# A change to a kernel

A Trainium2 kernel in raw Bass. Each change is traced through the code before it is run; then its result is given, and at the end why.

## The inputs

From the reference program:

~~~python
kernel_name = 'mk_flamingo_gated_d1_seqx_r4_68bb3c'
~~~

The reference program's inputs, by name, type and shape:

~~~text
x: float32 [16, 112, 512]
ctx_512: float32 [16, 375, 128]
g_xattn: float32 [1]
g_ffn: float32 [1]
L0_xattn_Wq: float32 [2048, 512]
L0_xattn_w_kc_q: float32 [16, 128, 384]
L0_xattn_w_kc_kv: float32 [16, 128, 128]
L0_xattn_W_qr: float32 [16, 384, 64]
L0_xattn_W_kr: float32 [16, 128, 64]
L0_xattn_Wo: float32 [512, 2048]
L0_ffn_gate_w: float32 [64, 512]
L0_ffn_gu_w: float32 [64, 256, 512]
L0_ffn_dp_w: float32 [64, 512, 128]
L0_ffn_sh_gate_w: float32 [128, 512]
L0_ffn_sh_up_w: float32 [128, 512]
L0_ffn_sh_down_w: float32 [512, 128]
L0_ffn_sh_gate1_w: float32 [1, 512]
~~~

## The kernel

This version passes the check below. Parts that the changes do not touch are left out, as marked.

~~~python
from contextlib import ExitStack
import numpy as np
import concourse.bass as bass
from concourse import mybir
F32 = mybir.dt.float32
F32R = mybir.dt.float32r
I32 = mybir.dt.int32
U32 = mybir.dt.uint32
ALU = mybir.AluOpType
ACT = mybir.ActivationFunctionType
AX_X = mybir.AxisListType.X
B, S, C = 16, 112, 512
L, D = 375, 128
H, K, Q, R = 16, 128, 384, 64
E, I, TOP = 64, 128, 8
EPS = 1e-5
P = 128
CJ = C // P
QC = 3
QW = Q // QC
QH = Q // 2
PERM = np.concatenate([np.arange(QW), QH + np.arange(QW), np.arange(QW, QH), QH + np.arange(QW, QH)])
LJ, LP = 3, L // 3
GB = 4
NG = B // GB
GT = GB * S
ROWS = H * S
RT = ROWS // P
TR = 96
MT = 3
CAP = TR * MT
ROUNDS = -(-(B * S - CAP) // TR)
STATIC = E * CAP
ENTRIES = STATIC + E * ROUNDS * TR
RING = 4
ROUND = 1.5 * 2 ** 23
def rope_tables(length, dim):
    inv = (1.0 / np.float32(10000.0) ** (np.arange(0, dim, 2, dtype=np.float32) / np.float32(dim))).astype(np.float32)
    f = (np.arange(length, dtype=np.float32)[:, None] * inv[None, :]).astype(np.float32)
    sin = np.repeat(np.sin(f), 2, axis=-1).astype(np.float32)
    cos = np.repeat(np.cos(f), 2, axis=-1).astype(np.float32)
    return sin, cos
def shape_constants():
    sq, cq = rope_tables(S, Q)
    sk, ck = rope_tables(L, D)
    sr = np.concatenate([-sq[:, :QH], sq[:, QH:]], axis=1)
    skn = np.concatenate([-sk[:, :D // 2], sk[:, D // 2:]], axis=1)
    cq, sr = cq[:, PERM], sr[:, PERM]
    sr[:, 2 * QW:] = np.concatenate([sr[:, -QW // 2:], sr[:, 2 * QW:-QW // 2]], axis=1)
    qt = lambda a: np.ascontiguousarray(a.T.reshape(QC, QW, S).transpose(1, 0, 2))
    lt = lambda a: np.ascontiguousarray(a.reshape(LJ, LP, D).transpose(1, 0, 2))
    tri = np.triu(np.ones((S, S), np.float32), 1)
    return {
        "c_cos_q": qt(cq), "c_sin_q": qt(sr), "c_cos_k": lt(ck), "c_sin_k": lt(skn),
        "c_ident": np.eye(P, dtype=np.float32),
        "c_before": tri,
        "c_ones": np.ones((S, P), np.float32),
        "c_expert": np.tile(np.arange(E, dtype=np.float32), (S, 1)),
        "c_token": np.ascontiguousarray(np.arange(B * S, dtype=np.float32).reshape(B, S).T),
        "c_minus_half": np.full((P, 1), -0.5, np.float32),
        "c_table": np.stack([B * S + np.arange(ENTRIES, dtype=np.float32) % CAP,
                             np.zeros(ENTRIES, np.float32)], axis=1),
        "c_expert_entries": np.tile(np.arange(E, dtype=np.float32) * CAP, (S, 1)),
        "c_expert_behind": np.tile(STATIC - CAP + np.arange(E, dtype=np.float32) * (ROUNDS * TR - CAP), (S, 1)),
        "c_pad_rows": np.zeros((CAP, C), np.float32),
    }
NQ = NG * H
NBK = -(-RT // 4)
TB = 4
TURN_LAG, ATTEND_LAG = 4, 2
ALL_LAGS = TURN_LAG + ATTEND_LAG + 1
HALF = GB // 2 * RT + ALL_LAGS
PASSES = [tuple(range(g * GB, (g + 1) * GB)) for g in range(NG - 1)] + [(B - 4, B - 3), (B - 2, B - 1)]
STEPS = ("norm", "turn", "router", "choose", "rank", "place", "shared", "scatter low", "scatter high")
SLOTS = (0, 1, 3, 4, 6, 7, 8, 9, 11)
NR = 24
R_LOGIT, R_VALUE, R_SHARED, R_MASK, R_SHIFT, R_RANKED, R_POS = 1, 2, 3, 7, 9, 15, 21
NF, NO, NX, NW, NV, NP = 6, 4, 8, 2, 4, 4
NE = 3
NXG = RING * CAP // P
NY = 2 * MT
GT_P, GT_R = STATIC // P, STATIC // TR
def between(g, slot):
    if g == 0:
        return []
    return [(step, (g - 1) * GB + i) for i in range(GB) for at, step in zip(SLOTS, STEPS) if 8 * i + at == slot]
LATE = {HALF + 2 + n * 3 // 2: (STEPS[n % len(STEPS)], B - GB + n // len(STEPS)) for n in range(2 * len(STEPS))}
B1, B2 = B - 2, B - 1
END = ([(s, B1, 6) for s in STEPS[:3]] + [(s, B2, 5) for s in STEPS[:2]] + [(s, B1, 6) for s in STEPS[3:7]]
       + [("router in", B2, 5)] + [(s, B1, 6) for s in STEPS[7:]] + [("router out", B2, 5)]
       + [(s, B2, 5) for s in STEPS[3:]])
ROPES = 7
def rope_done(m):
    return ROPES * (m // QC) + (2, 4, 7)[m % QC]
def scaled_by(n):
    if n % 2 == 0:
        return "act"
    g, t = n // (GB * RT), n % (GB * RT) + 2
    return "dve" if g == NG - 1 and HALF <= t else "pool"
SCALED = {}
for _n in range(B * RT):
    SCALED[_n] = scaled_by(_n), sum(scaled_by(m) == scaled_by(_n) for m in range(_n + 1))
def block_end(blk):
    return min(TB * blk + TB - 1, RT - 1)
def attend_at(t):
    i = t - TURN_LAG - ATTEND_LAG
    if not 0 <= i < GB * RT:
        return None
    b, tile = divmod(i, RT)
    return (b, tile // TB) if tile % TB == TB - 1 or tile == RT - 1 else None
def first_tile(x):
    return -(-x * CAP // P)
def tiles_for(x):
    return range(first_tile(x), first_tile(x + 1))
def build(nc, a, out):
    with ExitStack() as ctx:
        def kept(name, shape, dt=F32):
            return ctx.enter_context(nc.sbuf_tensor(name, shape, dt))
        def sem(name):
            return ctx.enter_context(nc.semaphore(name))
        bank = [ctx.enter_context(nc.psum_tensor(f"bank{i}", [P, 512], F32)) for i in range(8)]
        m_dram = nc.dram_tensor("m_dram", [H, QW, QC * D], F32).ap()
        wq_dram = nc.dram_tensor("wq_dram", [H, 2, P, CJ, K], F32).ap()
        wcq_dram = nc.dram_tensor("wcq_dram", [H, 2, K, Q], F32).ap()
        v_dram = nc.dram_tensor("v_dram", [H, D, C], F32).ap()
        xn2_dram = nc.dram_tensor("xn2_dram", [B * S + CAP, C], F32).ap()
        table = nc.dram_tensor("table", [ENTRIES, 2], F32).ap()
        cos_q = kept("cos_q", [QW, QC, S])
        sin_q = kept("sin_q", [QW, QC, S])
        cos_k = kept("cos_k", [LP, LJ, D])
        sin_k = kept("sin_k", [LP, LJ, D])
        ident = kept("ident", [P, P])
        before = kept("before", [S, S])
        ones = kept("ones", [S, P])
        expert = kept("expert", [S, E])
        token = kept("token", [S, B])
# ... lines 137 to 142 left out
        shared_out = kept("shared_out", [I, C])
        count = kept("count", [S, E])
        rounds = kept("rounds", [1, 1], I32)
        att_ctx = ExitStack()
        def sb(name, shape, dt=F32):
            return att_ctx.enter_context(nc.sbuf_tensor(name, shape, dt))
# ... lines 149 to 170 left out
        left = sb("left", [S, E])
        mask = sb("mask", [S, E])
        rank_sb = sb("rank_sb", [S, E])
        behind = sb("behind", [S, E])
# ... lines 175 to 185 left out
        with ExitStack() as turn_ctx:
            def turn_sb(name, shape, dt=F32):
                return turn_ctx.enter_context(nc.sbuf_tensor(name, shape, dt))
# ... lines 189 to 193 left out
        with ExitStack() as fold:
            def fsb(name, shape, dt=F32):
                return fold.enter_context(nc.sbuf_tensor(name, shape, dt))
# ... lines 197 to 201 left out
        q_t = [sb(f"q_t{p}", [D, GB, H, S], F32R) for p in "hl"]
        def q_rows(part, b, at, width):
            return q_t[part][:, b % GB, :, :].rearrange("d h s -> d (h s)")[:, at:at + width]
        att_ctx.close()
        w_gu = [kept(f"w_gu{i}", [P, CJ, 2 * I]) for i in range(NE)]
# ... lines 207 to 251 left out
        s_v_hi, s_v_lo, s_o, s_x2 = sem("s_v_hi"), sem("s_v_lo"), sem("s_o"), sem("s_x2_made")
        s_x2tr, s_x2t, s_sh, s_sh_a, s_route = sem("s_x2tr"), sem("s_x2t"), sem("s_sh"), sem("s_sh_a"), sem("s_route")
        s_xn2_st = sem("s_xn2_st")
        s_base_st = [sem(f"s_base_st{i}") for i in range(NX)]
# ... lines 256 to 269 left out
        def wait_attention_over(eng):
            eng.wait_ge(s_route, NR * B)
            eng.wait_ge(s_tab[0], 16 * TOP * (B // 2))
            eng.wait_ge(s_tab[1], 16 * TOP * (B // 2))
            eng.wait_ge(s_xn2_st, 16 * B)
            for i in range(NX):
                eng.wait_ge(s_base_st[i], 16 * (B // NX))
        def wait_adds_over(eng):
            eng.wait_ge(s_rounds, 5)
            for i in range(NY):
                eng.wait_ge(s_add[i], 16 * (E * MT // NY))
        def take(eng, name, value=1):
            eng.wait_ge(lp[name], value)
            eng.sem_clear(lp[name])
        def behind_loop(eng, body):
            n = eng.value_load(rounds[0:1, 0:1], min_val=0, max_val=ROUNDS)
            with eng.If(n > 0):
                with eng.Fori(0, n) as r:
                    with eng.Fori(0, E) as x:
                        body(eng, r, x)
        def sync(sp):
            sp.dma_start(ident[:], a["c_ident"]).then_inc(s_first, 16)
            sp.dma_start(minus_half[:], a["c_minus_half"]).then_inc(s_first, 16)
            def load_x(b):
                if b >= NX:
                    sp.wait_ge(s_base_st[b % NX], 16 * (b // NX))
                sp.dma_start(x_sb[b % NX][:], a["x"][b * S:(b + 1) * S, :]).then_inc(s_x[b % NX], 16)
            def load_wq(n):
                if n < H:
                    if n >= NW:
                        sp.wait_ge(s_wq_lo, n - NW + 1)
                    sp.dma_start(wq[n % NW][:], a["w_q"][n]).then_inc(s_wq_ld[n % NW], 16)
            def load_wcq(n):
                if n < H:
                    if n >= NW:
                        sp.wait_ge(s_wcq_lo, n - NW + 1)
                    sp.dma_start(wcq[n % NW][:], a["w_cq"][n]).then_inc(s_wcq_ld[n % NW], 16)
            def store_wq(n):
                if n < H:
                    sp.wait_ge(s_wq_hi, n + 1)
                    sp.wait_ge(s_wq_lo, n + 1)
                    for p in range(2):
                        sp.dma_start(wq_dram[n, p], wq_s[n % 2][p][:].bitcast(F32)).then_inc(s_wq_st[n % 2], 16)
            def store_wcq(n):
                if n < H:
                    sp.wait_ge(s_wcq_hi, n + 1)
                    sp.wait_ge(s_wcq_lo, n + 1)
                    for p in range(2):
                        sp.dma_start(wcq_dram[n, p], wcq_s[n % 2][p][:].bitcast(F32)).then_inc(s_wcq_st[n % 2], 16)
            def reload_wq(n):
                if H <= n < NQ:
                    sp.wait_ge(s_qp, n - 1)
                    if n == H:
                        for i in range(2):
                            sp.wait_ge(s_wq_st[i], 32 * H // 2)
                    for p in range(2):
                        sp.dma_start(wq_s[n % 2][p][:].bitcast(F32), wq_dram[n % H, p]).then_inc(s_wq_in[n % 2], 16)
            def reload_wcq(n):
                if H <= n < NQ:
                    sp.wait_ge(s_ql, QC * (n - 1))
                    if n == H:
                        for i in range(2):
                            sp.wait_ge(s_wcq_st[i], 32 * H // 2)
                    for p in range(2):
                        sp.dma_start(wcq_s[n % 2][p][:].bitcast(F32), wcq_dram[n % H, p]).then_inc(s_wcq_in[n % 2], 16)
            def load_mw(n):
                if n < NQ:
                    h = n % H
                    if n >= NW:
                        sp.wait_ge(s_qd, n - NW + 1)
                    sp.wait_ge(s_st[h % NF], 16 * (h // NF + 1))
                    sp.dma_start(m_w[n % NW][:], m_dram[h].rearrange("p (c d) -> p c d", d=D)).then_inc(s_mw_ld[n % NW], 16)
            def load_v(n):
                if n < len(PASSES) * H:
                    slot = H + n % H
                    if n >= NV:
                        sp.wait_ge(s_v_lo, n - NV + 1)
                    sp.wait_ge(s_st[slot % NF], 16 * (slot // NF + 1))
                    sp.dma_start(v_raw[n % NV][:], v_dram[n % H]).then_inc(s_vl[n % NV], 16)
            def load_wo(h):
                if h >= NO:
                    sp.wait_ge(s_fold, H + h - NO + 1)
                sp.dma_start(wo[:, h % NO, :], a["w_o"][h]).then_inc(s_wo[h % NO], 16)
            def load_context(b):
                if b:
                    sp.wait_ge(s_krope, 6 * (b - 1) + 3)
                sp.dma_start(kv_raw[:], a["ctx"][b].rearrange("(j p) d -> p j d", p=LP)).then_inc(s_kv, 16)
            def finish(step, b):
                if step == "norm":
                    sp.wait_ge(s_nm2, b + 1)
                    sp.dma_start(xn2_dram[b * S:(b + 1) * S, :], xn2[:]).then_inc(s_xn2_st, 16)
                if step == "shared":
                    sp.wait_ge(s_route, NR * (b + 1))
                    sp.dma_start(out[b * S:(b + 1) * S, :], x_sb[b % NX][:]).then_inc(s_base_st[b % NX], 16)
            for b in range(GB):
# ... lines 365 to 388 left out
            sp.dma_start(gates[:, 1:2], a["g_ffn"].partition_broadcast(P)).then_inc(s_late, 16)
            for dst, src in ((before, "c_before"), (ones, "c_ones"), (expert, "c_expert"), (token, "c_token"),
                             (expert_entries, "c_expert_entries"), (expert_behind, "c_expert_behind"),
                             (token_w, "token_w"), (shared_out, "shared_out")):
# ... lines 393 to 396 left out
            def passes(p):
                for h in range(H):
                    load_v(p * H + h + NV)
# ... lines 400 to 429 left out
            def load_expert(x):
                if x >= NE:
                    sp.wait_ge(s_ws_v, 2 * (x - NE + 1))
                sp.dma_start(w_gu[x % NE][:], a["w_gu"][x]).then_inc(s_ew[x % NE], 16)
                sp.dma_start(w_dp[x % NE][:], a["w_dp"][x]).then_inc(s_ew[x % NE], 16)
# ... lines 435 to 451 left out
            def body(eng, r, x):
                tile = STATIC // TR + x * ROUNDS + r
                eng.dma_start(w_gu[0][:], a["w_gu"][bass.ds(x, 1)].rearrange("one p j i -> p (one j) i"))\
                   .then_inc(lp["load"], 16)
                eng.dma_start(w_dp[0][:], a["w_dp"][bass.ds(x, 1)].rearrange("one i c -> i (one c)"))\
                   .then_inc(lp["load"], 16)
                eng.dma_start(l_entry[:], table.rearrange("(n m) w -> m n w", m=TR)[:, bass.ds(tile, 1), :]
                              .rearrange("m one w -> m (one w)")).then_inc(lp["load"], 16)
                take(eng, "stored")
            behind_loop(sp, body)
        def tensor(pe):
            def products(out_ap, weights, moving, first, last):
                (wh, wl), (mh, ml) = weights, moving
                pe.matmul(out_ap, wh, mh, start=first, stop=False)
                pe.matmul(out_ap, wh, ml, start=False, stop=False)
                return pe.matmul(out_ap, wl, mh, start=False, stop=last)
            def turn_x(b):
                pe.wait_ge(s_nm1, b + 1)
                if 0 < b < GB:
                    pe.wait_ge(s_xlow, b)
                if b >= GB:
                    pe.wait_ge(s_kt_lo, b - GB + 1)
                    if b % GB == 0 and b > GB:
                        pe.wait_ge(s_route, NR * (b - GB))
                for j in range(CJ):
                    m = pe.transpose(bank[7][:, j * S:(j + 1) * S], xn1[b % 2][:, j * P:(j + 1) * P], ident[0:S, 0:S])
                m.then_inc(s_xt, 1)
            def turn_context(b):
                pe.wait_ge(s_krope, 6 * (b + 1))
                if b == 0:
                    pe.wait_ge(s_fold_v, H)
                elif b + GB - 1 < B:
                    pe.wait_ge(s_xlow, b + GB)
                elif b == B - GB + 1:
                    pe.wait_ge(s_route, NR * (B - GB))
                elif b == B - 1:
                    pe.wait_ge(s_x2t, B - GB + 1)
                else:
# ... lines 490 to 513 left out
            def latent(g, h):
# ... lines 515 to 524 left out
                for c in range(QC):
# ... lines 526 to 528 left out
                    products(bank[1 + m % 4][0:QW, 0:GT], [w[:, c * QW:(c + 1) * QW] for w in wcq_s[n % 2]],
                             [x[:] for x in q_hk[h % 2]], True, True).then_inc(s_ql, 1)
            def to_context(g, h):
                n = g * H + h
                pe.wait_ge(s_mw_ld[n % NW], 16 * (n // NW + 1))
                if h:
                    pe.wait_ge(s_qd_lo, n)
                for c in range(QC):
                    pe.wait_ge(s_radd, QC * n + c + 1)
                    m = pe.matmul(bank[5][:, 0:GT], m_w[n % NW][:, c, :], q_rope[h % 2][:, c, :],
                                  start=(c == 0), stop=(c == QC - 1))
                m.then_inc(s_qd, 1)
            def score_tile(g, b, t):
                n = b * RT + t
                if t == 0:
                    pe.wait_ge(s_kt_lo, b + 1)
                    if b % GB == 0:
                        pe.wait_ge(s_qd_lo, (g + 1) * H)
                if n >= 3:
                    pe.wait_ge(s_exp, n - 2)
                products(bank[n % 3][:, 0:L + 1], [q_rows(p, b, t * P, P) for p in range(2)],
                         [k[:] for k in kv_t[b % 2]], True, True).then_inc(s_score, 1)
            def turn_tile(b, t):
                n = b * RT + t
                bk = 3 + n % 2
                who, value = SCALED[n]
                pe.wait_ge(s_scaled[who], value)
                if n >= 2:
                    pe.wait_ge(s_pt_lo, n - 1)
                if n == (B - GB) * RT + HALF - TURN_LAG:
                    pe.wait_ge(s_x2, B - GB + 1)
                for j in range(LJ):
                    m = pe.transpose(bank[bk][0:LP, j * P:(j + 1) * P], prob[n % NP][:, j * LP:(j + 1) * LP], ident[:])
                m.then_inc(s_pt, 1)
            def attend(g, b, blk):
                n, width = b * NBK + blk, min(TB, RT - TB * blk) * P
                bk = 5 + n % 2
                pe.wait_ge(s_pt_lo, b * RT + block_end(blk) + 1)
                if n >= 2:
                    pe.wait_ge(s_ctx_lo, n - 1)
                if b % GB == 0 and blk == 0 and g:
                    pe.wait_ge(s_route, NR * g * GB)
                if n == (B - 2) * NBK:
                    pe.wait_ge(s_x2, B - 2)
                for j in range(LJ):
                    m = products(bank[bk][:, 0:width], [k[:, j, :] for k in kv_r[b % 2]],
                                 [p[:, j, 0:width] for p in prob_t[n % 2]], j == 0, j == LJ - 1)
                m.then_inc(s_ctx, 1)
            def project_out(p):
                batches = PASSES[p]
                pe.wait_ge(s_ctx_lo, NBK * (batches[-1] + 1))
                if p < NG - 1:
                    pe.wait_ge(s_pt_lo, RT * (batches[-1] + 1))
                    pe.wait_ge(s_kt_lo, batches[-1] + 2)
                    pe.wait_ge(s_xlow, batches[-1] + GB + 1)
                elif p == NG - 1:
                    pe.wait_ge(s_pt_lo, RT * batches[0] + HALF - TURN_LAG)
                else:
                    pe.wait_ge(s_route, NR * (B - 2))
                for h in range(H):
                    n = p * H + h
                    pe.wait_ge(s_v_lo, n + 1)
                    for b in batches:
                        m = products(bank[4 + b % GB][0:S, :], [q[:, b % GB, h, :] for q in q_t],
                                     [v[:] for v in v_w[n % 2]], h == 0, h == H - 1)
                    m.then_inc(s_o, 1)
            def router_in(b, bk):
                pe.wait_ge(s_x2t, b + 1)
                if b == B - GB:
                    pe.wait_ge(s_kt_lo, B)
                for j in range(CJ):
                    m = pe.matmul(bank[bk][0:S, 0:E + 1 + 2 * I], xn2_t[:, j, :], token_w[:, j, :],
                                  start=(j == 0), stop=(j == CJ - 1))
                m.then_inc(s_sh, 1)
            def finish(step, b, bk):
                if step == "turn":
                    pe.wait_ge(s_nm2, b + 1)
                    if b % GB == 0 and b < B - GB:
                        pe.wait_ge(s_x2, b + GB)
                    elif b == B - 2:
                        pe.wait_ge(s_x2, B)
                    elif b == B - GB:
                        pe.wait_ge(s_kt_lo, B - 1)
                    elif b < B - 1:
                        pe.wait_ge(s_route, NR * b)
                    else:
                        pe.wait_ge(s_x2t, b)
                    for j in range(CJ):
                        m = pe.transpose(bank[7][:, j * S:(j + 1) * S], xn2[:, j * P:(j + 1) * P], ident[0:S, 0:S])
                    m.then_inc(s_x2tr, 1)
                if step in ("router", "router in"):
                    router_in(b, bk)
                if step == "rank":
                    pe.wait_ge(s_route, NR * b + R_MASK)
                    if b == B - 2:
                        pe.wait_ge(s_x2t, B)
                    pe.matmul(bank[7][0:S, 0:E], before[:], mask[:], start=True, stop=False)
                    pe.matmul(bank[7][0:S, 0:E], ones[:, 0:S], count[:], start=False, stop=True).then_inc(s_sh, 1)
                if step == ("place" if bk == 7 else "rank"):
                    pe.wait_ge(s_route, NR * b + (R_RANKED if bk == 7 else R_SHARED))
                    pe.transpose(bank[bk][:, 0:S], sh_w[:], ident[0:S, 0:S]).then_inc(s_sh, 1)
                if step == "place":
                    pe.wait_ge(s_sh_a, 4 * (b + 1))
                    pe.matmul(bank[bk][0:S, :], sh_wt[:], shared_out[:], start=True, stop=True).then_inc(s_sh, 1)
            pe.wait_ge(s_first, 32)
            for b in range(GB):
                turn_x(b)
            pe.wait_ge(s_fold_qr, 32)
            for h in range(H):
                bk = h % 8
                if h >= 8:
                    if h % 2:
                        pe.wait_ge(s_fold_v, (h - 8) // 2 + 1)
                    else:
                        pe.wait_ge(s_fold_a, (h - 8) // 2 + 1)
                if h == 7:
                    pe.wait_ge(s_xlow, GB)
                for c in range(QC):
                    m = pe.matmul(bank[bk][0:QW, c * D:(c + 1) * D], wqr[:, h, c * QW:(c + 1) * QW], wkr[:, h, :],
                                  start=True, stop=True)
                m.then_inc(s_fold, 1)
            pe.wait_ge(s_fold_kv, 16)
            for h in range(H):
                bk = h % 8
                pe.wait_ge(s_wo[h % NO], 16 * (h // NO + 1))
                if h % 2:
                    pe.wait_ge(s_fold_v, (h + 8) // 2 + 1)
                else:
                    pe.wait_ge(s_fold_a, (h + 8) // 2 + 1)
                pe.matmul(bank[bk][:], wkv[:, h, :], wo[:, h % NO, :], start=True, stop=True).then_inc(s_fold, 1)
            turn_context(0)
            for g in range(NG):
                for h in range(H + 2):
                    if h < H:
                        project(g, h)
                    if 1 <= h <= H:
                        latent(g, h - 1)
                    for step, b in between(g, 2 * h):
                        finish(step, b, 6)
                    if h >= 2:
                        to_context(g, h - 2)
                    for step, b in between(g, 2 * h + 1):
                        finish(step, b, 6)
                if g == 0:
# ... lines 673 to 694 left out
            wait_attention_over(pe)
            pe.matmul(bank[7][0:S, 0:E], ones[:, 0:S], count[:], start=True, stop=True).then_inc(s_total, 1)
            pe.wait_ge(s_index, 32)
            n = GT_P // 2
# ... lines 699 to 707 left out
            def turn(x):
                for n in tiles_for(x):
                    bk = n % 3
                    pe.wait_ge(s_xg[n % NXG], 16 * (n // NXG + 1))
                    if n >= 3:
                        pe.wait_ge(s_et_v, n - 2)
                    for j in range(CJ):
                        m = pe.transpose(bank[bk][:, j * P:(j + 1) * P], x_g[n % NXG][:, j * P:(j + 1) * P], ident[:])
                    m.then_inc(s_et, 1)
            def inner(x):
                pe.wait_ge(s_ws_v, 2 * (x + 1))
                pe.wait_ge(s_et_v, first_tile(x + 1))
                if x:
                    pe.wait_ge(s_inner, 4 * (x - 1) + 2)
                for bk, at in ((3, 0), (4, I)):
                    for j in range(CJ):
                        m = products(bank[bk][:, 0:CAP], [w[:, j, at:at + I] for w in w_gu_s[x % 2]],
                                     [t[:, j, x % RING * CAP:(x % RING + 1) * CAP] for t in xg_t], j == 0, j == CJ - 1)
                m.then_inc(s_gu, 1)
            def down(x):
                pe.wait_ge(s_inner, 4 * (x + 1))
                if x == 0:
                    pe.wait_ge(s_index_v, 3)
                for i in range(MT):
                    n = x * MT + i
                    if x and i % 2:
                        pe.wait_ge(s_y_v, x)
                    elif x:
                        pe.wait_ge(s_y_a, 2 * (x - 1) + i // 2 + 1)
                    products(bank[5 + i][0:TR, :], [w[:, i * TR:(i + 1) * TR] for w in e_inner_s[x % 2]],
                             [w[:] for w in w_dp_s[x % 3]], True, True).then_inc(s_down, 1)
            turn(0)
            for x in range(E + 1):
# ... lines 741 to 747 left out
            def body(eng, r, x):
# ... lines 749 to 752 left out
                take(eng, "turned")
                for bk, at in ((2, 0), (3, I)):
                    for j in range(CJ):
                        m = eng.matmul(bank[bk][:, 0:TR], w_gu[0][:, j, at:at + I], l_xt[:, j, :],
                                       start=(j == 0), stop=(j == CJ - 1))
                m.then_inc(lp["gu"], 1)
                take(eng, "inner")
                eng.matmul(bank[6][0:TR, :], e_inner[0][:, 0:TR], w_dp[0][:], start=True, stop=True)\
                   .then_inc(lp["down"], 1)
            behind_loop(pe, body)
        def vector(dve):
            def stats_x(b):
                dve.wait_ge(s_x[b % NX], 16 * (b // NX + 1))
                if b > GB:
                    dve.wait_ge(s_nm1, b)
                st = ln_stats[min(b, GB)]
                dve.bn_stats(st[:, 0:6], x_sb[b % NX][:]).then_inc(s_bn1, 1)
                dve.wait_ge(s_bn1, 2 * b + 1)
                dve.bn_aggr(st[:, 6:8], st[:, 0:6]).then_inc(s_bn1, 1)
            def norm_x(b):
                st = ln_stats[min(b, GB)]
                if b >= 2:
                    dve.wait_ge(s_xt, b - 1)
                dve.wait_ge(s_rs1, 2 * (b + 1))
                dve.tensor_scalar(xn1[b % 2][:], x_sb[b % NX][:], st[:, 6:7], st[:, 0:1], ALU.subtract, ALU.mult)\
                   .then_inc(s_nm1, 1)
            def turn_x(b):
                dve.wait_ge(s_xhi, b + 1)
                dve.tensor_tensor(xn_t[1][:, :, b % GB, :], bank[7][:, 0:CJ * S].rearrange("p (j s) -> p j s", j=CJ),
                                  xn_t[0][:, :, b % GB, :], ALU.subtract).then_inc(s_xlow, 1)
# ... lines 783 to 801 left out
            def turn_context(b):
                high, low = kv_t[b % 2]
                dve.wait_ge(s_kt_hi, b + 1)
                dve.tensor_tensor(low[:, 0:L], bank[7][:, 0:L], high[:, 0:L], ALU.subtract).then_inc(s_kt_lo, 1)
            def project(n):
                high, low = q_hk[n % 2]
                dve.wait_ge(s_hk_hi, n + 1)
                dve.tensor_tensor(low[:], bank[0][:, 0:GT], high[:], ALU.subtract).then_inc(s_hk_lo, 1)
            def latent(n):
                rope, half = q_rope[n % 2], QW // 2
                for c in range(QC):
# ... lines 813 to 820 left out
                    dve.tensor_tensor(rope[:, c, :].rearrange("p (b s) -> p b s", b=GB), src,
                                      cos_q[:, c, :].unsqueeze(1).to_broadcast([QW, GB, S]), ALU.mult).then_inc(s_rope, 1)
                    for at, to, size in ((0, 0, QW),) if c < 2 else ((0, half, half), (half, 0, half)):
                        table = sin_q[at:at + size, other, :].unsqueeze(1).to_broadcast([size, GB, S])
                        dve.tensor_tensor(q_sin[to:to + size, other, :].rearrange("p (b s) -> p b s", b=GB),
                                          src[at:at + size], table, ALU.mult).then_inc(s_rope, 1)
            def to_context(n):
                h = n % H
                dve.wait_ge(s_qd_hi, n + 1)
                dve.tensor_tensor(q_t[1][:, :, h, :], bank[5][:, 0:GT].rearrange("p (b s) -> p b s", b=GB),
                                  q_t[0][:, :, h, :], ALU.subtract).then_inc(s_qd_lo, 1)
            def score_tile(n):
                i = n % NP
                dve.wait_ge(s_score, n + 1)
                if n >= NP:
                    dve.wait_ge(s_exp, n - NP + 1)
                dve.tensor_reduce(row_max[:, i:i + 1], bank[n % 3][:, 0:L], AX_X, ALU.max, negate=True).then_inc(s_max, 1)
            def reciprocals(n):
                i = n % NP
                dve.wait_ge(s_exp, n + 1)
                if n >= NP:
                    who, value = SCALED[n - NP]
                    dve.wait_ge(s_scaled[who], value)
                dve.reciprocal(row_inv[:, i:i + 1], row_sum[:, i:i + 1]).then_inc(s_inv, 1)
            def normalise(n):
                i = n % NP
                if SCALED[n][0] == "dve":
                    dve.wait_ge(s_inv, n + 1)
                    dve.tensor_scalar(prob[i][:], prob[i][:], row_inv[:, i:i + 1], None, ALU.mult)\
                       .then_inc(s_scaled["dve"], 1)
            def split_low(b, t):
                n = b * RT + t
                high, low = (p[:, :, (t % TB) * P:(t % TB + 1) * P] for p in prob_t[(b * NBK + t // TB) % 2])
                dve.wait_ge(s_pt_hi, n + 1)
                dve.tensor_tensor(low, bank[3 + n % 2][0:LP, 0:LJ * P].rearrange("p (j r) -> p j r", j=LJ), high,
                                  ALU.subtract).then_inc(s_pt_lo, 1)
            def keep_context(b, blk):
                n, width = b * NBK + blk, min(TB, RT - TB * blk) * P
                dve.wait_ge(s_ctx_hi, n + 1)
                dve.tensor_tensor(q_rows(1, b, blk * TB * P, width), bank[5 + n % 2][:, 0:width],
                                  q_rows(0, b, blk * TB * P, width), ALU.subtract).then_inc(s_ctx_lo, 1)
# ... lines 862 to 866 left out
                    dve.tensor_tensor(low[:], v_raw[n % NV][:], high[:], ALU.subtract).then_inc(s_v_lo, 1)
                for b in PASSES[p]:
                    x, st = x_sb[b % NX], ln_stats[b % GB]
                    dve.wait_ge(s_o, (p + 1) * H)
                    if b == 0:
                        dve.wait_ge(s_tanh, 1)
                    dve.scalar_tensor_tensor(x[:], bank[4 + b % GB][0:S, :], tanh_g[0:S, 0:1], x[:], ALU.mult, ALU.add)\
                       .then_inc(s_x2, 1)
                    dve.wait_ge(s_x2, b + 1)
                    if b >= GB:
                        dve.wait_ge(s_nm2, b - GB + 1)
                    dve.bn_stats(st[:, 0:6], x[:]).then_inc(s_bn2, 1)
                    dve.wait_ge(s_bn2, 2 * b + 1)
                    dve.bn_aggr(st[:, 6:8], st[:, 0:6]).then_inc(s_bn2, 1)
            def router_out(b, bk):
                at = NR * b
                gate, up = (bank[bk][0:S, E + 1 + i * I:E + 1 + (i + 1) * I] for i in range(2))
                dve.wait_ge(s_sh_a, 4 * b + 2)
                if b:
                    dve.wait_ge(s_route, at)
                dve.tensor_copy(logit[:], bank[bk][0:S, 0:E + 1]).then_inc(s_route, 1)
                dve.scalar_tensor_tensor(sh_v[:], sh_t[:], 1.0, gate, ALU.add, ALU.mult).then_inc(s_route, 1)
                dve.wait_ge(s_route, at + R_VALUE)
                dve.scalar_tensor_tensor(sh_w[:], sh_v[:], 0.5, up, ALU.mult, ALU.mult).then_inc(s_route, 1)
            def choose(b):
                at, lg = NR * b, logit[:, 0:E]
                dve.wait_ge(s_route, at + R_SHARED)
                dve.max(top[:], lg).then_inc(s_route, 1)
                dve.wait_ge(s_route, at + 4)
                dve.max_index(top_i[:], top[:], lg).then_inc(s_route, 1)
                dve.match_replace(out=left[:], in_to_replace=top[:], in_values=lg, imm_value=-3.4028235e38)\
                   .then_inc(s_route, 1)
                dve.wait_ge(s_route, at + 6)
                dve.tensor_tensor(mask[:], left[:], lg, ALU.not_equal).then_inc(s_route, 1)
                dve.tensor_copy(pair[:, 0, :], top_i[:]).then_inc(s_route, 1)
                dve.tensor_scalar(small[:, 3:4], top[:, 0:1], -1.0, None, ALU.mult).then_inc(s_route, 1)
                dve.wait_ge(s_sh_a, 4 * b + 3)
                dve.reciprocal(small[:, 5:6], small[:, 4:5]).then_inc(s_route, 1)
                dve.wait_ge(s_route, at + 10)
                dve.tensor_tensor(small[:, 6:7], small[:, 5:6], tanh_g[0:S, 1:2], ALU.mult).then_inc(s_route, 1)
                dve.wait_ge(s_route, at + 11)
                if b >= 2:
                    dve.wait_ge(s_tab[b % 2], 16 * TOP * (b // 2))
                dve.tensor_scalar(entry[b % 2][:, :, 1], pair[:, 1, :], small[:, 6:7], None, ALU.mult).then_inc(s_route, 1)
                dve.tensor_copy(entry[b % 2][:, :, 0], token[:, b:b + 1].to_broadcast([S, TOP])).then_inc(s_route, 1)
            def place(b):
                at, ranks = NR * b, bank[7][0:S, 0:E]
                dve.wait_ge(s_sh, 4 * b + 2)
                dve.tensor_tensor(rank_sb[:], ranks, expert_entries[:], ALU.add).then_inc(s_route, 1)
                dve.scalar_tensor_tensor(behind[:], ranks, float(CAP), expert_behind[:], ALU.is_ge, ALU.mult)\
                   .then_inc(s_route, 1)
                dve.wait_ge(s_route, at + R_RANKED)
                dve.tensor_tensor(rank_sb[:], rank_sb[:], behind[:], ALU.add).then_inc(s_route, 1)
                dve.wait_ge(s_route, at + 16)
                dve.tensor_tensor(count[:], count[:], mask[:], ALU.add).then_inc(s_route, 1)
                each = [S, TOP, E]
                dve.tensor_tensor(scratch_e[:], expert[:].unsqueeze(1).to_broadcast(each),
                                  pair[:, 0, :].unsqueeze(2).to_broadcast(each), ALU.is_equal).then_inc(s_route, 1)
                dve.wait_ge(s_route, at + 18)
                dve.tensor_tensor(scratch_e[:], scratch_e[:], rank_sb[:].unsqueeze(1).to_broadcast(each), ALU.mult)\
                   .then_inc(s_route, 1)
                dve.wait_ge(s_route, at + 19)
                dve.tensor_reduce(pair[:, 2, :], scratch_e[:], AX_X, ALU.add).then_inc(s_route, 1)
                dve.wait_ge(s_route, at + 20)
                dve.tensor_copy(pos_i[b % 2][:], pair[:, 2, :]).then_inc(s_route, 1)
            def finish(step, b, bk):
                at = NR * b
                if step == "norm":
                    st = ln_stats[b % GB]
                    if b:
                        dve.wait_ge(s_xn2_st, 16 * b)
                        dve.wait_ge(s_x2tr, b)
                    dve.wait_ge(s_rs2, 2 * (b + 1))
                    dve.tensor_scalar(xn2[:], x_sb[b % NX][:], st[:, 6:7], st[:, 0:1], ALU.subtract, ALU.mult)\
                       .then_inc(s_nm2, 1)
                if step in ("router", "router out"):
                    router_out(b, bk)
                if step == "choose":
                    choose(b)
                if step == "place":
                    place(b)
                if step == "shared":
                    dve.wait_ge(s_sh, 4 * (b + 1))
                    dve.tensor_scalar(small[:, 1:2], small[:, 0:1], 1.0, 0.5, ALU.add, ALU.mult).then_inc(s_route, 1)
                    dve.wait_ge(s_route, at + R_POS + 1)
                    dve.tensor_tensor(small[:, 2:3], small[:, 1:2], tanh_g[0:S, 1:2], ALU.mult).then_inc(s_route, 1)
                    dve.wait_ge(s_route, at + R_POS + 2)
                    dve.scalar_tensor_tensor(x_sb[b % NX][:], bank[bk][0:S, :], small[:, 2:3], x_sb[b % NX][:],
                                             ALU.mult, ALU.add).then_inc(s_route, 1)
            dve.wait_ge(s_first, 32)
            for part in (*kv_t[0], *kv_t[1]):
                dve.tensor_scalar(part[:, L:L + 1], ident[:, 0:1], 0.0, None, ALU.mult).then_inc(s_pad, 1)
            dve.memset(count[:], 0.0).then_inc(s_pad, 1)
            for b in range(GB):
                stats_x(b)
# ... lines 962 to 1043 left out
            def turn(x):
                for n in tiles_for(x):
                    high, low = (t[:, :, n % NXG * P:(n % NXG + 1) * P] for t in xg_t)
                    dve.wait_ge(s_et_a, n + 1)
                    dve.tensor_tensor(low, bank[n % 3][:].rearrange("p (j t) -> p j t", j=CJ), high, ALU.subtract)\
                       .then_inc(s_et_v, 1)
            def split_expert(x):
                high, low = w_gu_s[x % 2]
                dve.wait_ge(s_ws_a, 2 * x + 1)
                dve.tensor_tensor(low[:], w_gu[x % NE][:], high[:], ALU.subtract).then_inc(s_ws_v, 1)
                high, low = w_dp_s[x % 3]
                dve.wait_ge(s_ws_a, 2 * x + 2)
                dve.tensor_tensor(low[:], w_dp[x % NE][:], high[:], ALU.subtract).then_inc(s_ws_v, 1)
# ... lines 1057 to 1071 left out
            def down(x):
                n = x * MT + 1
                dve.wait_ge(s_down, n + 1)
                if n >= NY:
                    dve.wait_ge(s_add[n % NY], 16 * (n // NY))
                dve.tensor_scalar(y_sb[n % NY][:], bank[6][0:TR, :], add_w[:, n:n + 1], None, ALU.mult).then_inc(s_y_v, 1)
# ... lines 1078 to 1088 left out
            def body(eng, r, x):
                take(eng, "load", 48)
                eng.tensor_copy(l_token[:], l_entry[:, 0:1]).then_inc(lp["token"], 1)
                take(eng, "tanh")
                eng.scalar_tensor_tensor(e_half[0][:, 0:TR], e_tanh[0][:, 0:TR], 1.0, bank[2][:, 0:TR], ALU.add,
                                         ALU.mult).then_inc(lp["half"], 1)
                take(eng, "half")
                eng.scalar_tensor_tensor(e_inner[0][:, 0:TR], e_half[0][:, 0:TR], 0.5, bank[3][:, 0:TR], ALU.mult,
                                         ALU.mult).then_inc(lp["inner"], 1)
            behind_loop(dve, body)
        def scalar(act):
            def turn_x(b):
                act.wait_ge(s_xt, b + 1)
                if b >= GB:
                    act.wait_ge(s_qp, b // GB * H)
                act.activation(xn_t[0][:, :, b % GB, :], bank[7][:, 0:CJ * S].rearrange("p (j s) -> p j s", j=CJ),
                               ACT.Copy).then_inc(s_xhi, 1)
            def turn_context(b):
                act.wait_ge(s_kt, b + 1)
                if b >= 2:
                    act.wait_ge(s_score, RT * (b - 1))
                act.activation(kv_t[b % 2][0][:, 0:L], bank[7][:, 0:L], ACT.Copy).then_inc(s_kt_hi, 1)
            def split_wq(n):
                if n < H:
                    act.wait_ge(s_wq_ld[n % NW], 16 * (n // NW + 1))
                    if n >= 2:
                        act.wait_ge(s_qp, n - 1)
                        act.wait_ge(s_wq_st[n % 2], 32 * (n // 2))
                    act.activation(wq_s[n % 2][0][:], wq[n % NW][:], ACT.Copy).then_inc(s_wq_hi, 1)
            def split_wcq(n):
                if n < H:
                    act.wait_ge(s_wcq_ld[n % NW], 16 * (n // NW + 1))
                    if n >= 2:
                        act.wait_ge(s_ql, QC * (n - 1))
                        act.wait_ge(s_wcq_st[n % 2], 32 * (n // 2))
                    act.activation(wcq_s[n % 2][0][:], wcq[n % NW][:], ACT.Copy).then_inc(s_wcq_hi, 1)
            def project(n):
                act.wait_ge(s_qp, n + 1)
                if n >= 2:
                    act.wait_ge(s_ql, QC * (n - 1))
                act.activation(q_hk[n % 2][0][:], bank[0][:, 0:GT], ACT.Copy).then_inc(s_hk_hi, 1)
            def to_context(n):
                g, h = divmod(n, H)
                act.wait_ge(s_qd, n + 1)
                if h == 0 and g:
                    act.wait_ge(s_o, g * H)
                if n == 0:
                    for i in range(NF):
                        act.wait_ge(s_st[i], 16 * len(range(i, 2 * H, NF)))
                act.activation(q_t[0][:, :, h, :], bank[5][:, 0:GT].rearrange("p (b s) -> p b s", b=GB), ACT.Copy)\
                   .then_inc(s_qd_hi, 1)
            def exponentials(n):
                i = n % NP
                act.wait_ge(s_max, n + 1)
                if n >= NP:
                    act.wait_ge(s_pt, n - NP + 1)
                    act.wait_ge(s_inv, n - NP + 1)
                act.activation(prob[i][:], bank[n % 3][:, 0:L], ACT.Exp, bias=row_max[:, i:i + 1],
                               accum_out=row_sum[:, i:i + 1]).then_inc(s_exp, 1)
            def normalise(n):
                i = n % NP
                if SCALED[n][0] == "act":
                    act.wait_ge(s_inv, n + 1)
                    act.activation(prob[i][:], prob[i][:], ACT.Copy, scale=row_inv[:, i:i + 1])\
                       .then_inc(s_scaled["act"], 1)
            def split_high(b, t):
                n, blk = b * RT + t, b * NBK + t // TB
                act.wait_ge(s_pt, n + 1)
                if blk >= 2:
                    act.wait_ge(s_ctx, blk - 1)
                act.activation(prob_t[blk % 2][0][:, :, (t % TB) * P:(t % TB + 1) * P],
                               bank[3 + n % 2][0:LP, 0:LJ * P].rearrange("p (j r) -> p j r", j=LJ), ACT.Copy)\
                   .then_inc(s_pt_hi, 1)
            def keep_context(b, blk):
                n, width = b * NBK + blk, min(TB, RT - TB * blk) * P
                act.wait_ge(s_ctx, n + 1)
                act.activation(q_rows(0, b, blk * TB * P, width), bank[5 + n % 2][:, 0:width], ACT.Copy)\
                   .then_inc(s_ctx_hi, 1)
            def project_out(p):
                for h in range(H):
                    n = p * H + h
                    act.wait_ge(s_vl[n % NV], 16 * (n // NV + 1))
                    if n >= 2:
                        act.wait_ge(s_o, n - 1)
                    act.activation(v_w[n % 2][0][:], v_raw[n % NV][:], ACT.Copy).then_inc(s_v_hi, 1)
            def router_out(b, bk):
                act.wait_ge(s_sh, 4 * b + 1)
                if b:
                    act.wait_ge(s_route, NR * b)
                act.activation(sh_t[:], bank[bk][0:S, E + 1:E + 1 + I], ACT.Tanh, scale=0.5).then_inc(s_sh_a, 1)
                act.activation(small[:, 0:1], bank[bk][0:S, E:E + 1], ACT.Tanh, scale=0.5).then_inc(s_sh_a, 1)
            def finish(step, b, bk):
                if step == "turn":
                    act.wait_ge(s_x2tr, b + 1)
                    if b:
                        act.wait_ge(s_sh, 4 * (b - 1) + 1)
                    act.activation(xn2_t[:], bank[7][:, 0:CJ * S].rearrange("p (j s) -> p j s", j=CJ), ACT.Copy)\
                       .then_inc(s_x2t, 1)
                if step in ("router", "router out"):
                    router_out(b, bk)
                if step == "choose":
                    act.wait_ge(s_route, NR * b + R_SHIFT)
                    act.activation(pair[:, 1, :], top[:], ACT.Exp, bias=small[:, 3:4], accum_out=small[:, 4:5])\
                       .then_inc(s_sh_a, 1)
                if step == ("place" if bk == 7 else "rank"):
                    act.wait_ge(s_sh, 4 * b + 3)
                    act.activation(sh_wt[:], bank[bk][:, 0:S], ACT.Copy).then_inc(s_sh_a, 1)
            act.dma_start(wqr[:], a["w_qr"]).then_inc(s_fold_qr, 16)
# ... lines 1197 to 1257 left out
            def turn(x):
                for n in tiles_for(x):
                    act.wait_ge(s_et, n + 1)
                    if n >= NXG:
                        act.wait_ge(s_gu, ((n - NXG + 1) * P - 1) // CAP + 1)
                    act.activation(xg_t[0][:, :, n % NXG * P:(n % NXG + 1) * P],
                                   bank[n % 3][:].rearrange("p (j t) -> p j t", j=CJ), ACT.Copy).then_inc(s_et_a, 1)
            def split_expert(x):
                act.wait_ge(s_ew[x % NE], 32 * (x // NE + 1))
                if x >= 2:
                    act.wait_ge(s_gu, x - 1)
                act.activation(w_gu_s[x % 2][0][:], w_gu[x % NE][:], ACT.Copy).then_inc(s_ws_a, 1)
                if x >= 3:
                    act.wait_ge(s_down, MT * (x - 2))
                act.activation(w_dp_s[x % 3][0][:], w_dp[x % NE][:], ACT.Copy).then_inc(s_ws_a, 1)
            def inner(x):
                act.wait_ge(s_gu, x + 1)
                if x >= 2:
                    act.wait_ge(s_inner, 4 * (x - 1))
                act.activation(e_tanh[x % 2][:], bank[3][:, 0:CAP], ACT.Tanh, scale=0.5).then_inc(s_tanh_e, 1)
            def down(x):
                for i in (0, 2):
                    n = x * MT + i
                    act.wait_ge(s_down, n + 1)
                    if n == 0:
                        act.wait_ge(s_index_v, 3)
                    if n >= NY:
                        act.wait_ge(s_add[n % NY], 16 * (n // NY))
                    act.activation(y_sb[n % NY][:], bank[5 + i][0:TR, :], ACT.Copy, scale=add_w[:, n:n + 1])\
                       .then_inc(s_y_a, 1)
# ... lines 1288 to 1298 left out
            def body(eng, r, x):
                take(eng, "turn")
                eng.activation(l_xt[:], bank[0][:, 0:CJ * TR].rearrange("p (j t) -> p j t", j=CJ), ACT.Copy)\
                   .then_inc(lp["turned"], 1)
                take(eng, "gu")
                eng.activation(e_tanh[0][:, 0:TR], bank[2][:, 0:TR], ACT.Tanh, scale=0.5).then_inc(lp["tanh"], 1)
                take(eng, "down")
                eng.activation(y_sb[0][:], bank[6][0:TR, :], ACT.Copy, scale=l_entry[:, 1:2]).then_inc(lp["y"], 1)
            behind_loop(act, body)
        def gpsimd(pool):
            def spread(st, s_bn, s_rs, b):
                pool.wait_ge(s_bn, 2 * (b + 1))
                pool.tensor_scalar(st[:, 0:1], st[:, 7:8], EPS, None, ALU.add).then_inc(s_rs, 1)
                pool.wait_ge(s_rs, 2 * b + 1)
                pool.tensor_tensor(st[:, 0:1], st[:, 0:1], minus_half[0:S, :], ALU.pow).then_inc(s_rs, 1)
            def split_wq(n):
                if n < H:
                    high, low = wq_s[n % 2]
                    pool.wait_ge(s_wq_hi, n + 1)
                    pool.tensor_tensor(low[:], wq[n % NW][:], high[:], ALU.subtract).then_inc(s_wq_lo, 1)
            def split_wcq(n):
                if n < H:
                    high, low = wcq_s[n % 2]
                    pool.wait_ge(s_wcq_hi, n + 1)
                    pool.tensor_tensor(low[:], wcq[n % NW][:], high[:], ALU.subtract).then_inc(s_wcq_lo, 1)
            def latent(n):
                o = q_rope[n % 2]
                for c in range(QC):
                    pool.wait_ge(s_rope, ROPES * n + (4, 4, 7)[c])
                    pool.tensor_tensor(o[:, c, :], o[:, c, :], q_sin[:, c, :], ALU.add).then_inc(s_radd, 1)
            def normalise(n):
                i = n % NP
                if SCALED[n][0] == "pool":
                    pool.wait_ge(s_inv, n + 1)
                    pool.tensor_scalar(prob[i][:], prob[i][:], row_inv[:, i:i + 1], None, ALU.mult)\
                        .then_inc(s_scaled["pool"], 1)
            def project_out(p):
                for b in PASSES[p]:
                    spread(ln_stats[b % GB], s_bn2, s_rs2, b)
            def finish(step, b):
                half = {"scatter low": range(TOP // 2), "scatter high": range(TOP // 2, TOP)}.get(step, ())
                for k in half:
                    if k % (TOP // 2) == 0:
                        pool.wait_ge(s_route, NR * b + R_POS)
                        pool.wait_ge(s_zero, 48)
                    pool.indirect_dma_start(table, bass.IndirectOffsetOnAxis(ap=pos_i[b % 2][:, k:k + 1], axis=0),
                                            entry[b % 2][:, k, :], None).then_inc(s_tab[b % 2], 16)
# ... lines 1346 to 1376 left out
            def gather(x):
                for n in tiles_for(x):
                    if n >= NXG:
                        pool.wait_ge(s_et, n - NXG + 1)
                    pool.indirect_dma_start(x_g[n % NXG][:], None, xn2_dram,
                                            bass.IndirectOffsetOnAxis(ap=gather_t[:, n:n + 1], axis=0))\
                        .then_inc(s_xg[n % NXG], 16)
# ... lines 1384 to 1405 left out
            def body(eng, r, x):
                take(eng, "token")
                eng.indirect_dma_start(x_g[0][0:TR, :], None, xn2_dram, bass.IndirectOffsetOnAxis(ap=l_token[:], axis=0))\
                   .then_inc(s_loop_gather, 16)
                eng.wait_ge(s_loop_gather, (r * E + x + 1) * 16)
                eng.nop().then_inc(lp["gather"], 1)
                take(eng, "y")
                eng.indirect_dma_start(out, bass.IndirectOffsetOnAxis(ap=l_token[:], axis=0), y_sb[0][:], None,
                                       compute_op=ALU.add).then_inc(s_loop_add, 16)
                eng.wait_ge(s_loop_add, (r * E + x + 1) * 16)
                eng.nop().then_inc(lp["stored"], 1)
# ... lines 1417 to 1423 left out
def lay_out(x, ctx_512, g_xattn, g_ffn, L0_xattn_Wq, L0_xattn_w_kc_q, L0_xattn_w_kc_kv, L0_xattn_W_qr, L0_xattn_W_kr,
# ... lines 1425 to 1443 left out
    arrays.update(shape_constants())
    return {k: np.ascontiguousarray(v) for k, v in arrays.items()}
def kernel(**inputs):
    import concourse.bacc as _bacc
    from concourse.bass_utils import run_bass_kernel_spmd as _run
    nc = _bacc.Bacc("TRN2", target_bir_lowering=False, num_devices=1)
    arrays = lay_out(**inputs)
    aps = {n: nc.dram_tensor(f"in_{n}", v.shape, mybir.dt.from_np(v.dtype), kind="ExternalInput").ap()
           for n, v in arrays.items()}
    out = nc.dram_tensor("out", [B * S + CAP, C], F32, kind="ExternalOutput").ap()
    build(nc, aps, out)
    r = _run(nc, [{f"in_{n}": v for n, v in arrays.items()}], core_ids=[0])
    return np.asarray(r.results[0]["out"])[:B * S].reshape(B, S, C)
~~~

## The check

Each version is built for the chip and then run in the instruction-level simulator with its race detector on. The run must end, and the outputs must be finite and agree with the reference within bounds. A version can fail by a data race, a semaphore race, a deadlock, NaN or inf, wrong values, a read of memory that it has not written, or a refusal by the build. The simulator fills memory that was never written with NaN and refuses most reads of bytes that still belong to an earlier tile. The race detector takes semaphore waits and drains, with what follows from them, as order. Queue order serves between TensorE's matmuls and transposes, except in the row-tile case below; on another engine it does not order a compute instruction's write after an earlier compute instruction's read, whatever the distance. It also counts as data races, when nothing orders them, two engines on one PSUM bank and 32-partition quadrant, reads included; two matmuls from different row tiles of one tiling mode into one bank and quadrant; and two Pool instructions in which different Q7 cores both read or both write the same 16 partitions, the cores being counted from each operand's start partition. A wait on an engine's compute instruction covers its earlier compute instructions. Most reads of SBUF or PSUM bytes last written under another tensor's name are refused, padding included.

## Change 1, to the kernel above

~~~diff
--- before.py
+++ after.py
@@ -72,7 +72,7 @@
 HALF = GB // 2 * RT + ALL_LAGS
 PASSES = [tuple(range(g * GB, (g + 1) * GB)) for g in range(NG - 1)] + [(B - 4, B - 3), (B - 2, B - 1)]
 STEPS = ("norm", "turn", "router", "choose", "rank", "place", "shared", "scatter low", "scatter high")
-SLOTS = (0, 1, 3, 4, 6, 7, 8, 9, 11)
+SLOTS = (0, 4, 6, 7, 9, 10, 11, 11, 11)
 NR = 24
 R_LOGIT, R_VALUE, R_SHARED, R_MASK, R_SHIFT, R_RANKED, R_POS = 1, 2, 3, 7, 9, 15, 21
 NF, NO, NX, NW, NV, NP = 6, 4, 8, 2, 4, 4
@@ -594,6 +594,8 @@
                     m.then_inc(s_o, 1)
             def router_in(b, bk):
                 pe.wait_ge(s_x2t, b + 1)
+                if 0 < b < B - GB:
+                    pe.wait_ge(s_route, NR * b)
                 if b == B - GB:
                     pe.wait_ge(s_kt_lo, B)
                 for j in range(CJ):
@@ -609,6 +611,8 @@
                         pe.wait_ge(s_x2, B)
                     elif b == B - GB:
                         pe.wait_ge(s_kt_lo, B - 1)
+                    elif b < B - GB:
+                        pe.wait_ge(s_route, NR * (b - 1) + R_RANKED)
                     elif b < B - 1:
                         pe.wait_ge(s_route, NR * b)
                     else:
~~~

### Trace

1. Hunks in order.
 - `SLOTS` becomes (0, 4, 6, 7, 9, 10, 11, 11, 11). It moves turn, router, choose, rank, place, shared and both scatters within `between`. This touches xn2, xn2_t, banks 6 and 7, s_x2tr, s_x2t, s_sh, s_sh_a, s_route, s_tab, s_base_st.
 - `router_in` gains `pe.wait_ge(s_route, NR * b)` for 0 < b < 12.
 - The PE `finish("turn")` gains `elif b < B - GB`, waiting for `NR * (b - 1) + R_RANKED`. It replaces the wait for NR*b at b = 1-3, 5-7, 9-11.

2. Slot range. `between` matches `8 * i + at` for i in 0..3. PE runs h = 0..17, thus slots 0..35, and the largest new slot is 24+11 = 35. No step is lost on PE. For i=0: norm 0, turn 4, router 6, choose 7, rank 9, place 10, shared and scatters 11. For i=1: norm 8, turn 12, router 14, choose 15, rank 17, place 18, shared 19. For i=3: turn 28, rank 33, place 34, shared 35. The only overtaking is norm(b+1) at 8, ahead of rank, place, shared and both scatters of b. The drivers on SP, DVE, ACT and Pool are left out. Whether they all reach slot 35 and odd slots cannot be read; old scatter high already used slot 35.

3. Does early norm(b+1) overwrite xn2 too soon? DVE waits `s_xn2_st, 16 * b` and `s_x2tr, b` with its own b. For batch 1 that is 16 and 1: store 0 landed and the transpose of batch 0 ended. Store 0 is at slot 0 and turn 0 at slot 4, both before slot 8. Its x_sb slot and ln_stats slot differ from batch 0's. The later shared(1) write of x_sb[1] follows DVE waits on s_route values incremented after norm(1). Order holds.

4. Bank 7 under the weaker wait. For b=1, PE turn writes bank 7 after `s_route >= 15`. Per batch the increments are router_out 1-3, choose 4-13, and place 14 and 15 for the two instructions that read `ranks`. Increment 15 thus comes after both reads; later place steps read SBUF only. The ACT read of turn 0 is covered because PE passed `s_x2t >= 1` in router 0. Middle trip b=6: NR*5+15 = 135, same reading. Last b=11: 240+15 = 255. For b=4 and 8 the first branch waits s_x2 = b+4; PE attention before it has passed NR*4 for b=8 (attend at g=1), and for b=4 no rank has touched bank 7 since none of group 0's... correction needed.

5. Correction to step 4: group 0's batches are finished in g=1's projection, so batch 4 is finished in g=2's. Before it, attend at g=1 waited for `s_route >= NR*4`. Batch 8 in g=3 comes after attend at g=2 with NR*8. Bank 7 is clean for both.

6. Bank 6. Router(b) overwrites what shared(b-1) reads, its increment 24. The old protection was in turn; now `router_in` waits NR*b. For b=1 that is 24, for b=11 it is 264. Batch 12 takes neither new wait, but attend at g=3 waits NR*12; batch 13 keeps NR*13 in turn. The router-to-rank transpose waits R_SHARED=3, and DVE had waited s_sh_a 4b+2, so ACT's reads are done too. Place waits s_sh_a 4(b+1).

7. xn2_t: ACT turn(1) waits `s_sh >= 1`, the router 0 matmul. Can ACT's turn now run beside rank 0's DVE reads in bank 7? PE's transposes come after 15, so the reads have ended.

8. Semaphore orders. s_sh is router, rank matmul, rank transpose, place: 1..4. s_sh_a is 2, 3, 4. All keep their order because slots rise and batch b's place (8b+10) precedes router b+1 (8b+14). The s_route writer is DVE alone, and shared (8b+11) precedes router_out b+1. No step of two batches interleaves on these counts.

9. Scratch. mask in choose(b+1), sh_w in router_out(b+1), small[:,0:1] in ACT router_out: DVE has waited s_sh 4(b+1) in shared(b), and ACT waits NR*(b+1). entry and pos_i of parity b%2 wait for s_tab of b-2, whose scatters are at slot 8(b-2)+11, before choose b at 8b+7.

10. Deadlock? PE turn at 12 needs DVE place at 10; router at 14 needs DVE shared at 11; DVE place at 10 needs PE rank at 9; shared at 11 needs PE place at 10. Pool at 11 needs route 21, from slot 10. SP stores at 11 after DVE 11. Each points back or sideways. SP's prefetches around its slot are left out, so its blocking at h=5 cannot be settled; no printed line closes a cycle.

11. Into attention: turn_x(8) waits NR*4, turn_x(12) NR*8, turn_context(13) NR*12, and attend covers bank 6. The later shared at slot 35 is inside all of these.

12. Forecast: a pass. The riskiest access is the transpose of batch b into bank 7 before batch b-1's routing ends, closed by `NR * (b - 1) + R_RANKED`; bank 6 is closed by the added router wait. The remainder of risk lies in the unseen drivers, as a hang.

Verdict before the run: it passes the check (chance of passing: 82 in 100).

### Result

The version passed the check. It also gave the right result on a Trainium2 chip.

## Why change 1 passed

A near version failed with a data race:

~~~text
PsumBankConflict: PSUM bank conflict (core 0): DVE READ(bank7) and the earlier PE WRITE(bank7) both use PSUM bank 7, partitions 0-31, and nothing orders them: the earlier instruction is PE instruction #1312 and engine DVE is only synchronized with PE instructions through #1307.
Prior Instruction I-3309 :  PE Matmult out=[dt.float32@bank7_set+336:[[512, 128], [1, 112]]] in=[dt.float32@ident_set:[[128, 112], [1, 112]], dt.float32@xn2_set+384:[[512, 112], [1, 128]]] start_tensor_calc=True stop_tensor_calc=True is_transpose=True tile_size=(128, 128) tile_position=(0, 0)  update:S[s_x2tr]++1
[cut]
~~~

From that version to this one (the hunks that bear on the fault; one other is left out):

~~~diff
--- before.py
+++ after.py
@@ -73,6 +73,5 @@
 PASSES = [tuple(range(g * GB, (g + 1) * GB)) for g in range(NG - 1)] + [(B - 4, B - 3), (B - 2, B - 1)]
 STEPS = ("norm", "turn", "router", "choose", "rank", "place", "shared", "scatter low", "scatter high")
-SLOTS, BATCH_SLOTS = (0, 4, 6, 7, 10, 11, 12, 12, 13), 7
-RANKS = CJ * S
+SLOTS = (0, 4, 6, 7, 9, 10, 11, 11, 11)
 NR = 24
 R_LOGIT, R_VALUE, R_SHARED, R_MASK, R_SHIFT, R_RANKED, R_POS = 1, 2, 3, 7, 9, 15, 21
@@ -85,5 +84,5 @@
     if g == 0:
         return []
-    return [(step, (g - 1) * GB + i) for i in range(GB) for at, step in zip(SLOTS, STEPS) if BATCH_SLOTS * i + at == slot]
+    return [(step, (g - 1) * GB + i) for i in range(GB) for at, step in zip(SLOTS, STEPS) if 8 * i + at == slot]
 LATE = {HALF + 2 + n * 3 // 2: (STEPS[n % len(STEPS)], B - GB + n // len(STEPS)) for n in range(2 * len(STEPS))}
 B1, B2 = B - 2, B - 1
@@ -611,5 +612,7 @@
                     elif b == B - GB:
                         pe.wait_ge(s_kt_lo, B - 1)
-                    elif B - GB < b < B - 1:
+                    elif b < B - GB:
+                        pe.wait_ge(s_route, NR * (b - 1) + R_RANKED)
+                    elif b < B - 1:
                         pe.wait_ge(s_route, NR * b)
                     else:
@@ -624,7 +627,6 @@
                     if b == B - 2:
                         pe.wait_ge(s_x2t, B)
-                    pe.matmul(bank[7][0:S, RANKS:RANKS + E], before[:], mask[:], start=True, stop=False)
-                    pe.matmul(bank[7][0:S, RANKS:RANKS + E], ones[:, 0:S], count[:], start=False, stop=True)\
-                      .then_inc(s_sh, 1)
+                    pe.matmul(bank[7][0:S, 0:E], before[:], mask[:], start=True, stop=False)
+                    pe.matmul(bank[7][0:S, 0:E], ones[:, 0:S], count[:], start=False, stop=True).then_inc(s_sh, 1)
                 if step == ("place" if bk == 7 else "rank"):
                     pe.wait_ge(s_route, NR * b + (R_RANKED if bk == 7 else R_SHARED))
@@ -913,5 +915,5 @@
                 dve.tensor_copy(entry[b % 2][:, :, 0], token[:, b:b + 1].to_broadcast([S, TOP])).then_inc(s_route, 1)
             def place(b):
-                at, ranks = NR * b, bank[7][0:S, RANKS:RANKS + E]
+                at, ranks = NR * b, bank[7][0:S, 0:E]
                 dve.wait_ge(s_sh, 4 * b + 2)
                 dve.tensor_tensor(rank_sb[:], ranks, expert_entries[:], ALU.add).then_inc(s_route, 1)
~~~

With the `NR * b` wait gone from turn, the transposes of batch b could start while DVE may still read the ranks of batch b-1 in bank 7. The line that prevents this is `pe.wait_ge(s_route, NR * (b - 1) + R_RANKED)`. In `place`, the two DVE reads of `ranks` make increments 14 and 15, and `R_RANKED` is 15, so both have ended.

The near version had no such wait for b = 1-3, 5-7 and 9-11. It put the ranks at columns 448 to 511, beside the transposes in columns 0 to 447, and packed batches 7 slots apart. Turn of the next batch then fell at slot 7+4 = 11, one after rank at 10. The message names a transpose of xn2 with output offset 336, update `s_x2tr`, against a DVE read of bank 7. The reader is likely `place`, which waits only for `s_sh`. Separate columns do not help: the PSUM page and the check both count by bank and 32-partition quadrant.

Bank 6 is closed by the new `NR * b` wait in `router_in`, which orders the router matmul after increment 24 of the previous batch, where `shared` reads that bank. At b = 4, 8 and 12 the waits `NR * g * GB` in `attend` also guard both banks. Per the PSUM page such a collision is a real hardware error; the near version on a chip is not run.

The trace in hindsight. The forecast was right. Step 4 decided it by counting increments 14 and 15 as the two bank reads; step 6 closed bank 6.

Step 4 also says "for b=4 no rank has touched bank 7", which is false: the ranks of batches 0 to 3 are made there during g=1. Step 5 corrects this with the `attend` wait of NR*4 = 96 at g=1, and NR*8 = 192 at g=2 for batch 8. Step 1 is wrong to say that both scatters move: scatter low goes from 9 to 11, but scatter high is at 11 in both versions.

Steps 2 and 10 left open whether the SP, DVE, ACT and Pool drivers reach slot 35 and form no cycle, because those lines are left out. The passing run settles both for this version.

To carry over. When a schedule change weakens a wait in front of a PSUM write, count the semaphore increments up to the last read of that bank and quadrant by another engine. Moving one of the two to other columns of the same bank does not remove the need for the wait.
